# A change to a kernel

A Trainium2 kernel in raw Bass. Each change is traced through the code before it is run; then its result is given, and at the end why.

## The inputs

From the reference program:

~~~python
kernel_name = 'mk_sandwich_d1_jaxref_r8_2a0493'
~~~

The reference program's inputs, by name, type and shape:

~~~text
L0_attn_x: float32 [4, 512, 256]
L0_attn_Wq: float32 [2048, 256]
L0_attn_Wkv: float32 [256, 256]
L0_attn_Wkvh: float32 [32, 256]
L0_attn_Wg: float32 [32, 256]
L0_attn_Wout: float32 [256, 2048]
L0_ffn_router: float32 [256, 8]
L0_ffn_w_up_gate: float32 [8, 256, 352]
L0_ffn_w_down: float32 [8, 176, 256]
L0_ffn_shared_w_up_gate: float32 [256, 1408]
L0_ffn_shared_w_down: float32 [704, 256]
~~~

## The kernel

This version passes the check below. Parts that the changes do not touch are left out, as marked.

~~~python
from contextlib import ExitStack
import numpy as np
import concourse.bass as bass
from concourse import mybir
F32 = mybir.dt.float32
F32R = mybir.dt.float32r
BF16 = mybir.dt.bfloat16
U32 = mybir.dt.uint32
ALU = mybir.AluOpType
ACT = mybir.ActivationFunctionType
AX = mybir.AxisListType
P = 128
EPS = 1e-5
NT = 4
ROW_AT = [0, 128, 384, 768]
COL_AT = [0, 512, 896, 1152]
PACKED = 1280
S_BANKS = [[3], [2, 0], [1]]
PT_BANKS = [[0], [1, 3], [2]]
def s_slot(nt):
    return {3: (0, 0), 2: (1, 0), 0: (1, 384), 1: (2, 0)}[nt]
def pt_slot(mt):
    return {0: (0, 0), 1: (1, 0), 3: (1, 384), 2: (0, 0)}[mt]
def decoder_layer(nc, x, wq, w0, wout, cos_t, sin_t, ident, causal, before, iota8,
                  router, w_up, w_dn, sw_up, sw_dn, out, dims):
    B, SEQ, H, D, E, NE, NS, CAP, HID, SHID = dims
# ... lines 27 to 30 left out
    UNITS = H * B
    H2 = HID - P
    UPW = 3 * P - (P - 64 - H2)
    SCALE = float(1.0 / np.sqrt(D))
# ... lines 35 to 57 left out
    inv_dram = nc.dram_tensor("inverse_sums", [UNITS, SEQ], F32).ap()
# ... lines 59 to 62 left out
    with ExitStack() as ctx:
        def sem(name):
            return ctx.enter_context(nc.semaphore(name))
        ps = [ctx.enter_context(nc.psum_tensor(f"ps{i}", [P, 512], F32)) for i in range(8)]
        ps_qo = ps[0]
        ps_s = [ps[1], ps[2], ps[3]]
        ps_pt = [ps[4], ps[5]]
        ps_acc = [ps[6], ps[7]]
        slab0 = -(-nc.sbuf_base // 32) * 32
        KB = 1024
        SLAB = 207 * KB
        ctx.enter_context(nc.sbuf_tensor("slab", [P, SLAB // 4], F32))
        def place(name, at, shape, dt=F32):
            return nc.alloc_sbuf_tensor_at(name, [P] + list(shape), dt, offset=slab0 + at)
        X_AT, XT_HI, XT_LO, Y_AT = 0, 16 * KB, 32 * KB, 48 * KB
        R1 = 64 * KB
        R2 = R1 + 40 * KB
        PT_AT = R2 + 72 * KB
# ... lines 81 to 94 left out
        q_sw = place("q_sw", Y_AT, [SEQ])
        q_cos = place("q_cos", Y_AT + 2 * KB, [SEQ])
        kh_row = place("kh_row", Y_AT + 4 * KB, [2, SEQ])
        q_hi = place("q_hi", Y_AT + 8 * KB, [2, SEQ], F32R)
        k_hi = place("k_hi", Y_AT + 12 * KB, [2, SEQ], F32R)
        PLAIN = 2
        q_rot = place("q_rot", Y_AT + 8 * KB, [PLAIN, SEQ])
        kh = place("kh", Y_AT + 12 * KB, [PLAIN, SEQ])
# ... lines 103 to 111 left out
        k_lo = place("k_lo", R2 + 44 * KB, [2, SEQ], F32R)
# ... lines 113 to 117 left out
        pt = place("pt", PT_AT, [2, PACKED])
        rope_sb = place("rope_sb", ROPE, [2 * SEQ])
        cos_sb, sin_sb = rope_sb[:, 0:SEQ], rope_sb[:, SEQ:2 * SEQ]
# ... lines 121 to 126 left out
        k_sw = place("k_sw", R2 + 42 * KB, [SEQ])
# ... lines 128 to 153 left out
        def split_view(n, at=0):
# ... lines 155 to 158 left out
        at = R2
# ... lines 160 to 169 left out
        at = R2 + 32 * KB
# ... lines 171 to 189 left out
        vcol = small("vcol", [TPB, B * H])
# ... lines 191 to 207 left out
        id_in, rope_in, consts_in, w0_in = sem("id_in"), sem("rope_in"), sem("consts_in"), sem("w0_in")
# ... lines 209 to 213 left out
        dve_c = sem("dve_c")
        w0_hi_ready, w0_split, rt_hi_ready, consts_made = (
            sem("w0_hi_ready"), sem("w0_split"), sem("rt_hi_ready"), sem("consts_made"))
# ... lines 217 to 236 stand in the diff
        var2_ready, rstd2_ready, std2_ready, shift_ready = (
            sem("var2_ready"), sem("rstd2_ready"), sem("std2_ready"), sem("shift_ready"))
        xn2_ready, out_normed = sem("xn2_ready"), sem("out_normed")
# ... lines 240 to 264 left out
        def head(i):
            return i % H
        def batch(i):
            return i // H
# ... lines 269 to 283 left out
        def xg_src(bank):
            return ps[2][:, 0:EO * P].rearrange("p (o n) -> p o n", o=EO) if bank == 2 else ps[bank][:]
# ... lines 286 to 289 left out
        GATE_BANK, KEY_BANK, VALUE_BANK = [2, 4, 5, 6], [1, 5, 6, 7], [7, 6, 7, 6]
# ... lines 291 to 308 left out
        def scatters_of(b, i):
            at = [route_step(b) + n for n in SCATTER_AT]
            return [m for m in range(2 * TPB) if at[m] == i or (i == UNITS and at[m] >= UNITS)]
        LOGIT_BANK = [None, None, 4, 6]
        TOKEN_AT = [(3, SPARE_AT), (3, SPARE_AT), (6, 0), (7, 0)]
# ... lines 314 to 335 left out
        def _(sp):
# ... lines 337 to 351 left out
                                     wout[d * WCH:(d + 1) * WCH].rearrange("h d e -> d h e")).then_inc(wo_in[d], 16)
            sp.wait_ge(hc_ready, 1)
# ... lines 354 to 361 stand in the diff
            def spread_inverse(i):
                sp.wait_ge(inv_ready, i + 1)
# ... lines 364 to 372 left out
            def load_shared(part):
                for n, a, at, p_, a2, at2, w in RUNS:
                    if p_ == part:
                        wide, wide2 = min(P, SHID - a * P), SHW[part][a2]
                        src = sw_up[n][:, :, 2 * P * a:2 * P * a + 2 * wide].rearrange("p o (k w) -> p o k w", k=2)
                        dst = sw_raw[part][:, :, 2 * P * a2:2 * P * a2 + 2 * wide2].rearrange("p o (k w) -> p o k w", k=2)
                        for o in range(EO):
                            sp.dma_start(dst[:, o, :, at2:at2 + w], src[:, o, :, at:at + w]).then_inc(sw_in, 16)
# ... lines 381 to 385 left out
            for i in range(UNITS):
# ... lines 387 to 392 left out
                if i + 5 < UNITS:
# ... lines 394 to 400 left out
                if i + 2 < UNITS:
                    spread_inverse(i + 2)
            sp.wait_ge(proj_psum, UNITS)
# ... lines 404 to 449 left out
        def _(act):
            act.dma_start(x_sb[:, 2:TPB, :], x_v[0, :, 2:TPB, :]).then_inc(x_in_rest, 16)
# ... lines 452 to 458 stand in the diff
            def normalize_x(b):
                act.wait_ge(xshift_ready, b)
                if b >= 2:
                    act.wait_ge(xt_psum, (b - 1) * EO)
                for t in range(TPB):
                    g = b * TPB + t
                    act.activation(xn[:, b % 2, t, :], x_sb[:, g, :], ACT.Identity, scale=rstd[:, g:g + 1],
                                   bias=shift[:, g:g + 1]).then_inc(xn_ready, 1)
            def head_of(b):
                for o in range(EO):
                    act.wait_ge(xt_psum, b * EO + o + 1)
                    act.copy(xt_hi[:, o, tok(b)], ps[TURN_BANKS[b][o]][:]).then_inc(xt_hi_ready, 1)
            def gates_of(b):
                act.wait_ge(gate_psum, b + 1)
                rows, src = slice(2 * H * b, 2 * H * (b + 1)), ps[GATE_BANK[b]]
                if b:
                    act.copy(kvh_t[rows, :], src[0:2 * H, :])
                    act.copy(f_t[rows, :], src[2 * H:4 * H, :]).then_inc(gate_copied, 1)
                else:
                    act.activation(f_t[rows, :], src[2 * H:4 * H, :], ACT.Sigmoid).then_inc(gate_copied, 1)
            def sigmoids():
# ... lines 480 to 491 stand in the diff
            def head_of_wq(h0, h1):
                act.wait_ge(wq_in[h0 // WCH], 16)
                act.copy(wq_hi[:, h0:h1, :, :].rearrange("p h o d -> p (h o d)"),
                         wq_raw[:, h0:h1, :].rearrange("p h n -> p (h n)")).then_inc(wq_hi_ready, 1)
# ... lines 496 to 507 stand in the diff
                    act.wait_ge(max_ready, 3 * i + (k + 1))
                    if i >= 2:
                        act.wait_ge(pt_psum, 3 * (i - 1))
                    for nt in tiles:
                        bank, at = s_slot(nt)
                        w = P * (nt + 1)
                        ins = act.activation(prob[:, i % 2, ROW_AT[nt]:ROW_AT[nt] + w], ps_s[bank][:, at:at + w], ACT.Exp,
                                             scale=-1.0, bias=neg_max[:, i % 2, nt:nt + 1], accum_out=row_sum[:, i % 2, nt:nt + 1])
                    ins.then_inc(exp_ready, 1)
            def first_turned(i):
                act.wait_ge(pt_psum, 3 * i + 1)
                if i >= 2:
                    act.wait_ge(o_psum, i - 1)
# ... lines 521 to 526 stand in the diff
                    act.wait_ge(s_psum, 3 * (i - 1))
                act.copy(k_hi[:, i % 2, :], kh_row[:, i % 2, :]).then_inc(kh_hi_ready, 1)
            def head_of_queries(i):
                act.wait_ge(q_sum_ready, i + 1 - PLAIN)
                if i >= 2:
                    act.wait_ge(s_psum, 3 * (i - 1))
                act.copy(q_hi[:, i % 2, :], q_sw[:]).then_inc(q_hi_ready, 1)
            def head_of_output(i):
# ... lines 535 to 537 left out
                act.copy(o_hi[:, i % 2, :], o_t[:]).then_inc(o_hi_ready, 1)
            def x_normed(b, tiles=range(TPB)):
                act.wait_ge(shift_ready, b + 1)
                if b == 0:
                    act.wait_ge(kh_scaled, 2 * H - PLAIN)
                elif b == 1:
                    act.wait_ge(rows_known, 1)
                    act.wait_ge(o_psum, 2 * H)
                else:
                    act.wait_ge(q_psum, UNITS)
                for t in tiles:
                    g = b * TPB + t
                    act.activation(xn2_tile(g), x_sb[:, g, :], ACT.Identity, scale=rstd[:, g:g + 1],
                                   bias=shift[:, g:g + 1]).then_inc(xn2_ready, 1)
            def head_of_quarter(b, n):
# ... lines 553 to 555 left out
                act.copy(xt_hi[:, o, at:at + 2 * P], ps_s[SPARE][:, SPARE_AT:SPARE_AT + 2 * P]).then_inc(xt_hi_ready, 1)
            def half_of_logits(b, half):
                act.wait_ge(logit_psum, 2 * b + half + 1)
                act.wait_ge(o_psum, H * (b + 2))
                act.copy(logit_rows[b][0:32, half * 2 * P:(half + 1) * 2 * P], ps_s[SPARE][0:32, SPARE_AT:SPARE_AT + 2 * P]) \
                    .then_inc(logit_copied, 1)
            def turned_head(b):
                for o in range(EO):
                    act.wait_ge(xt_psum, halves(b, o + 1))
                    act.copy(xt_hi[:, o, tok(b)], ps[turn_bank(b, o)][:]).then_inc(xt_hi_ready, 1)
# ... lines 566 to 570 left out
            def logits_copied(g):
                act.wait_ge(logit_psum, logit_parts(g))
                act.copy(logit_rows[g][0:32, :], ps[LOGIT_BANK[g]][0:32, :]).then_inc(logit_copied, 1)
            def factors_as_columns(k):
                act.wait_ge(vcol_psum, k + 1)
                if k:
                    src = ps[5][:].rearrange("p (m b c) -> p m b c", m=TPB, b=B)[:, :, 1:, H:]
                    act.copy(vcol[:, :, H:].rearrange("p m (b h) -> p m b h", b=B - 1), src).then_inc(vcol_ready, 1)
                else:
                    src = ps[6][:, 0:TPB * 2 * H].rearrange("p (m c) -> p m c", m=TPB)[:, :, H:]
                    act.copy(vcol[:, :, 0:H], src).then_inc(vcol_ready, 1)
# ... lines 582 to 584 left out
            act.copy(w0_hi[:], w0_raw[:]).then_inc(w0_hi_ready, 1)
            head_of_wq(0, WCH)
            head_of(0)
# ... lines 588 to 610 stand in the diff
            head_of(3)
            for h in range(WO_FIRST):
# ... lines 613 to 626 stand in the diff
                if i + 3 < UNITS:
                    head_of_keys(i + 3)
                if wq_head(i) is not None:
                    head_of_wq(wq_head(i), wq_head(i) + 1)
                if i == UNITS - 1:
# ... lines 632 to 635 left out
                if i + 2 < UNITS:
                    exps(i + 2, [0])
                if i + 3 < UNITS:
# ... lines 639 to 641 left out
                if i + 2 < UNITS:
                    exps(i + 2, [1, 2])
                if i == UNITS - 2:
                    x_normed(ROUTED)
                head_of_output(i)
                for b, n in routes(i):
                    if 0 <= n < 4:
                        head_of_quarter(b, n)
                    elif 4 <= n < 6:
                        half_of_logits(b, n - 4)
            def first_sum(j):
                for half in range(2):
                    act.wait_ge(sy_psum, 2 * j + half + 1)
                    t = j * TPB + 2 * half
                    act.copy(y_sb[:, t:t + 2, :].rearrange("p t e -> p (t e)"), ps[6 + half][:]).then_inc(sy_taken, 1)
# ... lines 657 to 670 left out
            def expert_head(e):
                for k, (bank, dst) in enumerate(XG_BANKS):
                    act.wait_ge(xg_psum, 3 * e + (k + 1))
                    act.copy(xg_dst(xg_hi, dst), xg_src(bank)).then_inc(xg_hi_ready, 1)
            def expert_steps(e0, last):
                for r in range(2):
# ... lines 677 to 687 left out
                    for k, (t0, n) in enumerate(YO_BANKS):
                        act.wait_ge(yo_psum, 3 * e + (k + 1))
                        act.copy(yo[:, t0:t0 + n, :], ps[6 + k % 2][:, 0:n * E]).then_inc(yo_ready, 1)
            def down_head(e, r):
                act.wait_ge(dn_in[r], 8 * (e - r) + 16)
                act.copy(dn_hi, dn_sb[:, r, 0, :])
                act.copy(dn2_both[0:LO, :], dn_sb[0:LO, r, 1, :])
                act.copy(dn2_both[LO:LO + H2, :], dn_sb[0:H2, r, 1, :]).then_inc(dn_hi_ready, 1)
# ... lines 696 to 701 left out
            for n, (t0, t1) in enumerate(LAST_LN):
# ... lines 703 to 707 left out
                for t in range(t0, t1):
                    act.activation(y_sb[:, t, :], y_sb[:, t, :], ACT.Identity, scale=rstd[:, t:t + 1],
                                   bias=out_shift[:, t:t + 1]).then_inc(out_normed, 1)
        @block.tensor
        def _(pe):
            pe.wait_ge(id_in, 16)
            def turn_x(b):
# ... lines 715 to 718 left out
                if b == 3:
                    pe.wait_ge(k_cos_ready, 3)
# ... lines 721 to 729 left out
            def gates(b):
                pe.wait_ge(w0_split, 1)
                pe.wait_ge(xt_lo_ready, (b + 1) * EO)
                if b == 2:
                    pe.wait_ge(k_cos_ready, 2)
                project_rows(ps[GATE_BANK[b]][:], slice(2 * P, 3 * P), b).then_inc(gate_psum, 1)
            def keys(b):
# ... lines 737 to 739 left out
                project_rows(ps[KEY_BANK[b]][:], slice(0, P), b).then_inc(k_psum, 1)
# ... lines 741 to 748 left out
            def turn_factors(k):
                pe.wait_ge(hc_ready, k + 1)
                bank, n = (5, 2 * H * B) if k else (6, 2 * H)
                if not k:
                    pe.wait_ge(v_ready, 2)
                for mt in range(TPB):
                    ins = pe.transpose(ps[bank][:, mt * n:(mt + 1) * n], hc_t[0:n, mt * P:(mt + 1) * P], id_f[0:n, 0:n])
# ... lines 756 to 762 stand in the diff
                if i < H:
                    pe.wait_ge(wq_ready, wq_part(i) + 1)
                h, b = head(i), batch(i)
                three_pass(pe, ps_qo[:], lambda o: wq_hi[:, h, o, :], lambda o: wq_lo[:, h, o, :],
# ... lines 767 to 773 stand in the diff
                    if i:
                        pe.wait_ge(exp_ready, 3 * (i - 1) + (k + 1))
                    for nt in tiles:
                        bank, at = s_slot(nt)
                        w = P * (nt + 1)
                        qs = slice(nt * P, (nt + 1) * P)
                        passes = ((q_rot, kh),) if i < PLAIN else ((q_hi, k_hi), (q_hi, k_lo), (q_lo, k_hi))
                        for j, (q_, k_) in enumerate(passes):
                            ins = pe.matmul(ps_s[bank][:, at:at + w], q_[:, r, qs], k_[:, r, 0:w],
                                            start=(nt == tiles[0] and j == 0),
                                            stop=(nt == tiles[-1] and j == len(passes) - 1))
                    ins.then_inc(s_psum, 1)
            def turn_probs(i, groups):
                pe.wait_ge(exp_ready, 3 * i + 3)
                for k in groups:
                    if k == 0 and i:
# ... lines 790 to 795 stand in the diff
                        pe.wait_ge(pt_first_ready, i + 1)
                    for mt in PT_BANKS[k]:
                        bank, at = pt_slot(mt)
                        for nt in range(mt, NT):
                            src = ROW_AT[nt] + mt * P
                            dst = at + (nt - mt) * P
                            ins = pe.transpose(ps_pt[bank][:, dst:dst + P], prob[:, i % 2, src:src + P], id_f[:])
# ... lines 803 to 815 stand in the diff
                                        start=(mt == 0), stop=(mt == PT_BANKS[-1][-1]))
                ins.then_inc(o_psum, 1)
            def gather_output(i):
                h, b, r = head(i), batch(i), i % 2
# ... lines 820 to 832 left out
            def turn(b):
                pe.wait_ge(xn2_ready, (b + 1) * TPB)
                if b == ROUTED:
                    pe.wait_ge(exp_ready, 3 * UNITS)
# ... lines 837 to 853 left out
            def spare_free(i):
                for b, n in routes(i):
                    if 0 < n <= 4:
                        pe.wait_ge(xt_lo_ready, quarters(b, n))
                    elif 4 < n <= 6:
                        pe.wait_ge(logit_copied, 2 * b + n - 4)
                    elif n == TURN_LOGITS + 1:
                        pe.wait_ge(token_taken, b + 1)
                    elif n == POSITIONS + 1:
                        pe.wait_ge(pos_taken, b + 1)
            def route_piece(i):
                spare_free(i)
                for b, n in routes(i):
                    if 0 <= n < 10 and i + 2 < UNITS:
# ... lines 868 to 870 left out
                    elif 4 <= n < 6:
                        half_of_logits(b, n - 4)
                    elif n == TURN_LOGITS:
                        turn_logits(b)
                    elif n == POSITIONS:
# ... lines 876 to 880 left out
            def turn_logits(g):
                pe.wait_ge(logit_copied, logit_parts(g))
                bank, at = TOKEN_AT[g]
                for t in range(TPB):
                    ins = pe.transpose(ps[bank][:, at + t * 32:at + (t + 1) * 32], logit_rows[g][0:32, t * P:(t + 1) * P],
# ... lines 886 to 902 left out
            pe.wait_ge(k_cos_ready, 1)
# ... lines 904 to 920 left out
            for i in range(UNITS):
                if i:
                    turn_probs(i, [0, 1])
                if i + 2 < UNITS:
# ... lines 925 to 927 left out
                if i + 2 < UNITS:
                    scores(i + 2, [2])
                if i == UNITS - 1:
# ... lines 931 to 934 left out
                if i == 1:
                    pe.wait_ge(v_ready, B)
                    pe.wait_ge(k_cos_ready, B)
                if i:
                    gather_output(i - 1)
                if i + 4 < UNITS:
                    queries(i + 4)
            gather_output(UNITS - 1)
# ... lines 943 to 1050 left out
        def _(dve):
# ... lines 1052 to 1063 left out
            def stats_of_x(b):
# ... lines 1065 to 1073 left out
                if b:
                    done(ins)
                    dve.tensor_scalar(neg_mean[:, ts], mv[:, ts, 0], -1.0, None, ALU.mult)
# ... lines 1077 to 1079 left out
            def normalize_first():
                dve.wait_ge(std_ready, 1)
                done(dve.reciprocal(rstd[:, 0:TPB], std[:, 0:TPB]))
                for t in range(TPB):
                    dve.tensor_scalar(xn[:, 0, t, :], x_sb[:, t, :], mv[:, t, 0:1], rstd[:, t:t + 1],
                                      ALU.subtract, ALU.mult).then_inc(xn_ready, 1)
            def rest_of(b):
                for o in range(EO):
# ... lines 1088 to 1097 stand in the diff
                n = 2 * H * B if k else 2 * H
                dve.wait_ge(f_ready, 1) if k else dve.wait_ge(gate_copied, 1)
                dve.memset(fcum_t[0:n, 0:1], 1.0)
                done(dve.tensor_tensor_scan(fcum_t[0:n, 1:SEQ], f_t[0:n, 0:SEQ - 1], ones_t[0:n, 0:SEQ - 1], 1.0,
                                            ALU.mult, ALU.mult))
            def scaled_gates(k):
                n = 2 * H * B if k else 2 * H
                done(dve.tensor_tensor(kvh_t[0:n, :], kvh_t[0:n, :] if k else ps[GATE_BANK[0]][0:n, :], fcum_t[0:n, :], ALU.mult))
            def sums_of_gates(k):
                n = 2 * H * B if k else 2 * H
                if k:
# ... lines 1109 to 1116 stand in the diff
                    dve.wait_ge(s_psum, 3 * i + (k + 1))
                    for nt in S_BANKS[k]:
                        bank, at = s_slot(nt)
                        s_ = ps_s[bank][:, at:at + P * (nt + 1)]
# ... lines 1121 to 1142 stand in the diff
                if i:
                    dve.wait_ge(o_lo_ready, i)
                dve.tensor_tensor(o_t[:], ps_qo[:], inv_row[:, i % 2, :], ALU.mult).then_inc(o_ready, 1)
# ... lines 1146 to 1152 left out
            def rest_of_wo(h):
                dve.wait_ge(wo_hi_ready, h + 1)
                dve.tensor_tensor(wo_lo[:, h, :], wo_raw[:, h, :], wo_hi[:, h, :].bitcast(F32), ALU.subtract) \
# ... lines 1156 to 1160 left out
            def tile_stats(t0, t1, src):
                for t in range(t0, t1):
                    ins = dve.bn_stats(stats[:, t, :], src(t))
# ... lines 1164 to 1175 left out
            def normalize_y(b, t):
                dve.wait_ge(rstd2_ready, 2 * b + 1)
                g = b * TPB + t
                dve.tensor_scalar(y_tile(b, t), y_tile(b, t), mv[:, g, 0:1], rstd[:, g:g + 1],
                                  ALU.subtract, ALU.mult).then_inc(y_n_ready, 1)
# ... lines 1181 to 1183 left out
            def shift_of(ts, shift):
                dve.scalar_tensor_tensor(shift[:, ts], mv[:, ts, 0], -1.0, rstd[:, ts], ALU.mult, ALU.mult) \
# ... lines 1186 to 1189 left out
            def rest_of_turned(b):
                for o in range(EO):
                    dve.wait_ge(xt_hi_ready, halves(b, o + 1))
                    dve.tensor_tensor(xt_lo[:, o, tok(b)], ps[turn_bank(b, o)][:], xt_hi[:, o, tok(b)].bitcast(F32),
                                      ALU.subtract).then_inc(xt_lo_ready, 1)
            def split_shared(n):
# ... lines 1196 to 1199 left out
                dve.tensor_tensor(sw_lo, sw_raw[n], sw_hi.bitcast(F32), ALU.subtract).then_inc(sw_split, 1)
            def first_scaled_keys(i):
                dve.wait_ge(kh_row_in[i], 16)
                dve.wait_ge(kt_ready, 1)
                dve.tensor_tensor(kh[:, i, :], kt[:, tok(0)], kh_row[:, i, :], ALU.mult).then_inc(kh_ready, 1)
            def rest_of_quarter(b, n):
# ... lines 1206 to 1208 left out
                dve.tensor_tensor(xt_lo[:, o, at:at + 2 * P], ps_s[SPARE][:, SPARE_AT:SPARE_AT + 2 * P],
                                  xt_hi[:, o, at:at + 2 * P].bitcast(F32), ALU.subtract).then_inc(xt_lo_ready, 1)
            def best_experts(g):
                logit, top, top_at = tables[g][0:3]
                dve.wait_ge(token_psum, g + 1)
                bank, at = TOKEN_AT[g]
                turned = ps[bank][:, at:at + TPB * 32].rearrange("p (t c) -> p t c", t=TPB)
# ... lines 1216 to 1223 left out
            def choose(g):
                logit, top, top_at, top_f, oh = tables[g][0:5]
                ins = dve.tensor_tensor(gap[:, group_tiles(g)], top[:, :, 1], top[:, :, 0], ALU.subtract)
# ... lines 1227 to 1234 left out
                ins = dve.tensor_tensor_scan(counts[g][:].rearrange("p e t -> p (e t)"),
                                             same_expert[:].rearrange("p e t -> p (e t)"),
                                             chosen[g][:].rearrange("p e t -> p (e t)"), 0.0, ALU.mult, ALU.add)
# ... lines 1238 to 1242 left out
            def find_slots(g):
# ... lines 1244 to 1249 left out
                for k in range(2):
                    ins = dve.tensor_tensor(pos_oh[:, k, :, :], oh[:, k, :, :], pos_sb[:], ALU.mult)
# ... lines 1252 to 1254 left out
                dve.scalar_tensor_tensor(slot[:], expert_of, float(CAP), pos[:, :, ts], ALU.mult, ALU.add)
                done(dve.tensor_scalar(keep[:, :, ts], pos[:, :, ts], float(CAP), None, ALU.is_lt))
                done(dve.scalar_tensor_tensor(slot_in[:], keep[:, :, ts], -SKIP, slot[:], ALU.mult, ALU.add))
                dve.tensor_scalar(at_in[:, :, ts], slot_in[:], SKIP, None, ALU.add).then_inc(slots_ready, 1)
                done(dve.tensor_scalar(pos[:, :, ts], pos[:, :, ts], float(CAP - 1), None, ALU.min))
                dve.scalar_tensor_tensor(at_out[:, :, ts], expert_of, float(CAP), pos[:, :, ts], ALU.mult, ALU.add) \
                    .then_inc(rows_known, 1)
            stats_of_x(0)
            normalize_first()
# ... lines 1264 to 1288 stand in the diff
            for h in range(WO_FIRST):
                rest_of_wo(h)
            for i in range(UNITS):
# ... lines 1292 to 1297 left out
                if i + 1 < UNITS:
# ... lines 1299 to 1313 left out
                for b, n in routes(i):
                    if 1 <= n < 5:
                        rest_of_quarter(b, n - 1)
                    elif n == TURN_LOGITS + 1:
                        if b:
                            dve.wait_ge(kh_scaled, 3 * H - PLAIN)
                        best_experts(b)
                    elif n == TURN_LOGITS + 2:
                        choose(b)
                    elif n == POSITIONS + 1:
                        find_slots(b)
# ... lines 1325 to 1346 stand in the diff
                for i in tiles:
                    w, n = SHW[j // B][i], SHG[j // B][i]
# ... lines 1349 to 1351 left out
                    dve.tensor_tensor(s_hid[0:w, j % 2, i, :], s_sg[0:w, i, :], ups, ALU.mult).then_inc(s_hid_ready, 1)
# ... lines 1353 to 1389 left out
            done(dve.tensor_tensor(cw[:, 1, :], cw[:, 0, :], egap[:], ALU.mult))
            done(dve.tensor_tensor(cw[:], cw[:], keep[:], ALU.mult))
            def expert_rest(e):
                for k, (bank, o) in enumerate(XG_BANKS):
                    dve.wait_ge(xg_hi_ready, 3 * e + (k + 1))
                    dve.tensor_tensor(xg_dst(xg_lo, o), xg_src(bank), xg_dst(xg_hi, o).bitcast(F32),
                                      ALU.subtract).then_inc(xg_ready, 1)
            def expert_steps(e0, last):
                for r in range(2):
                    e = e0 + r
                    for c in range(2):
# ... lines 1401 to 1404 left out
                        dve.tensor_tensor(hid[:, c, :], sg[:, c, :], ps[4][:, 0:HC], ALU.mult).then_inc(gu_free, 1)
# ... lines 1406 to 1408 left out
                        dve.tensor_tensor(hid_lo[:, cs], hid[:, c, :], hid_hi[:, cs].bitcast(F32),
                                          ALU.subtract).then_inc(hid_ready, 1)
                        dve.wait_ge(silu_ready, 2 * m + 2)
                        dve.tensor_tensor(hid2[0:H2, c, :], sg2[0:H2, c, :], ps[5][64:64 + H2, 0:HC],
                                          ALU.mult).then_inc(gu_free, 1)
# ... lines 1414 to 1416 left out
                        dve.tensor_tensor(hid2_both[LO:LO + H2, cs], hid2[0:H2, c, :],
                                          hid2_both[0:H2, cs].bitcast(F32), ALU.subtract).then_inc(hid_ready, 1)
# ... lines 1419 to 1429 left out
            def routed_sum(pair):
                for k in range(2):
                    for t in range(2 * pair, 2 * pair + 2):
# ... lines 1433 to 1436 left out
                        dve.scalar_tensor_tensor(y_sb[:, t, :], got[:, g % GR, :], cw[:, k, t:t + 1], y_sb[:, t, :],
                                                 ALU.mult, ALU.add).then_inc(got_used, 1)
# ... lines 1439 to 1472 left out
        def _(pool):
# ... lines 1474 to 1476 left out
            pool.tensor_tensor(w0_lo[:], w0_raw[:], w0_hi[:].bitcast(F32), ALU.subtract).then_inc(w0_split, 1)
            def rest_of_wq(h0, h1):
                pool.wait_ge(wq_hi_ready, wq_part(h0) + 1)
                hs = slice(h0, h1)
                pool.tensor_tensor(wq_lo[:, hs, :, :].rearrange("p h o d -> p (h o d)"),
                                   wq_raw[:, hs, :].rearrange("p h n -> p (h n)"),
                                   wq_hi[:, hs, :, :].bitcast(F32).rearrange("p h o d -> p (h o d)"),
                                   ALU.subtract).then_inc(wq_ready, 1)
            def inverse_std(b):
# ... lines 1486 to 1489 left out
                pool.tensor_tensor(shift[:, ts], neg_mean[:, ts], rstd[:, ts], ALU.mult).then_inc(xshift_ready, 1)
            def constants():
# ... lines 1492 to 1494 left out
                pool.wait_ge(rt_hi_ready, 1)
                pool.tensor_tensor(rt_lo[:], rt_raw[:], rt_hi[:].bitcast(F32), ALU.subtract)
# ... lines 1497 to 1510 stand in the diff
                if i < PLAIN:
                    pool.tensor_tensor(q_rot[:, i, :], q_cos[:], q_sw[:], ALU.add).then_inc(q_ready, 1)
                else:
                    pool.tensor_tensor(q_sw[:], q_cos[:], q_sw[:], ALU.add).then_inc(q_sum_ready, 1)
            def rest_of_queries(i):
# ... lines 1516 to 1521 stand in the diff
                    .then_inc(kh_scaled, 1)
            def rest_of_output(i):
                pool.wait_ge(o_hi_ready, i + 1)
                pool.tensor_tensor(o_lo[:, i % 2, :], o_t[:], o_hi[:, i % 2, :].bitcast(F32), ALU.subtract) \
# ... lines 1526 to 1544 left out
                    if m == 0 and b == 0:
                        pool.wait_ge(slots_cleared, 8 * 16)
                    scatter(b, m)
# ... lines 1548 to 1565 stand in the diff
            for i in range(UNITS):
                if i:
# ... lines 1568 to 1575 stand in the diff
                for b in range(B - 1):
                    n = i - back_step(b)
                    if n == 2 or n == 9:
                        inverse_std2(b, n // 9)
                    if n == 5 or n == 7:
                        add_y(b, n // 7)
                for b in range(ROUTED):
                    scatters(b, i)
                if i + 3 < UNITS:
# ... lines 1585 to 1587 left out
            rest_of_output(UNITS - 1)
            for b in range(ROUTED):
                scatters(b, UNITS)
# ... lines 1591 to 1597 left out
            def split_up(e, r, first):
# ... lines 1599 to 1604 left out
                pool.tensor_tensor(lo, up_raw[:, r, :, :], hi.bitcast(F32), ALU.subtract).then_inc(up_ready, 1)
            def rest_of_down(e, r):
                pool.wait_ge(dn_hi_ready, e + 1)
                pool.tensor_tensor(dn_lo, dn_sb[:, r, 0, :], dn_hi.bitcast(F32), ALU.subtract)
                pool.tensor_tensor(dn2_lo[0:H2, :], dn_sb[0:H2, r, 1, :], dn2_both[0:H2, :].bitcast(F32),
                                   ALU.subtract).then_inc(dn_ready, 1)
# ... lines 1611 to 1631 left out
def kernel(**inputs):
# ... lines 1633 to 1639 left out
    B, SEQ, E = x.shape
    D = wkv.shape[0] // 2
    H = wq.shape[0] // D
# ... lines 1643 to 1670 left out
    arrays = {
# ... lines 1672 to 1676 left out
        "sin_t": _np.concatenate([-sin, sin]).astype(f32),
# ... lines 1678 to 1694 left out
~~~

## The check

Each version is built for the chip and then run in the instruction-level simulator with its race detector on. The run must end, and the outputs must be finite and agree with the reference within bounds. A version can fail by a data race, a semaphore race, a deadlock, NaN or inf, wrong values, a read of memory that it has not written, or a refusal by the build. The simulator fills memory that was never written with NaN and refuses most reads of bytes that still belong to an earlier tile. The race detector takes semaphore waits and drains, with what follows from them, as order. Queue order serves between TensorE's matmuls and transposes, except in the row-tile case below; on another engine it does not order a compute instruction's write after an earlier compute instruction's read, whatever the distance. It also counts as data races, when nothing orders them, two engines on one PSUM bank and 32-partition quadrant, reads included; two matmuls from different row tiles of one tiling mode into one bank and quadrant; and two Pool instructions in which different Q7 cores both read or both write the same 16 partitions, the cores being counted from each operand's start partition. A wait on an engine's compute instruction covers its earlier compute instructions. Most reads of SBUF or PSUM bytes last written under another tensor's name are refused, padding included.

## Change 1, to the kernel above

~~~diff
--- before.py
+++ after.py
@@ -217,20 +217,22 @@
         var_ready, std_ready, xn_ready = sem("var_ready"), sem("std_ready"), sem("xn_ready")
         rstd_ready, xshift_ready = sem("rstd_ready"), sem("xshift_ready")
         xt_psum, xt_hi_ready, xt_lo_ready = sem("xt_psum"), sem("xt_hi_ready"), sem("xt_lo_ready")
-        k_psum, k_swapped, k_cos_ready, k_sin_ready, kt_ready = (
-            sem("k_psum"), sem("k_swapped"), sem("k_cos_ready"), sem("k_sin_ready"), sem("kt_ready"))
+        k_psum, k_cos_ready, k_sin_ready, kt_ready = (
+            sem("k_psum"), sem("k_cos_ready"), sem("k_sin_ready"), sem("kt_ready"))
         gate_psum, gate_copied, v_psum = sem("gate_psum"), sem("gate_copied"), sem("v_psum")
         v_ready = sem("v_ready")
         f_ready, hc_ready, vcol_psum, vcol_ready = sem("f_ready"), sem("hc_ready"), sem("vcol_psum"), sem("vcol_ready")
         wq_hi_ready, wq_ready, wo_hi_ready, wo_ready = (
             sem("wq_hi_ready"), sem("wq_ready"), sem("wo_hi_ready"), sem("wo_ready"))
-        q_psum, q_swapped, q_cos_ready, q_sin_ready, q_sum_ready, q_hi_ready, q_ready = (
-            sem("q_psum"), sem("q_swapped"), sem("q_cos_ready"), sem("q_sin_ready"), sem("q_sum_ready"),
+        q_psum, q_cos_ready, q_sin_ready, q_sum_ready, q_hi_ready, q_ready = (
+            sem("q_psum"), sem("q_cos_ready"), sem("q_sin_ready"), sem("q_sum_ready"),
             sem("q_hi_ready"), sem("q_ready"))
-        kh_scaled, kh_hi_ready, kh_ready = sem("kh_scaled"), sem("kh_hi_ready"), sem("kh_ready")
+        kh_scaled, kh_hi_ready, kh_ready, k_lo_ready = (
+            sem("kh_scaled"), sem("kh_hi_ready"), sem("kh_ready"), sem("k_lo_ready"))
         s_psum, max_ready, exp_ready, inv_ready = sem("s_psum"), sem("max_ready"), sem("exp_ready"), sem("inv_ready")
         inv_stored, inv_row_in = ([sem(f"{n}{r}") for r in range(2)] for n in ("inv_stored", "inv_row_in"))
-        pt_psum, pt_first_ready, pt_rest_ready = sem("pt_psum"), sem("pt_first_ready"), sem("pt_rest_ready")
+        pt_psum, pt_first_ready, pt_second_ready, pt_rest_ready = (
+            sem("pt_psum"), sem("pt_first_ready"), sem("pt_second_ready"), sem("pt_rest_ready"))
         o_psum, o_ready, o_hi_ready, o_lo_ready = sem("o_psum"), sem("o_ready"), sem("o_hi_ready"), sem("o_lo_ready")
         proj_psum, y_taken = sem("proj_psum"), sem("y_taken")
         y_n_ready, x2_ready = sem("y_n_ready"), sem("x2_ready")
@@ -354,8 +356,10 @@
             sp.dma_start(kvh_dram[0:2 * H, :], hc_t[0:2 * H, :]).then_inc(kvh_stored, 16)
             sp.wait_ge(kvh_stored, 16)
             def load_kh_row(i):
-                if i >= 2:
+                if 2 <= i < 2 + PLAIN:
                     sp.wait_ge(kh_ready, i - 1)
+                elif i >= 2 + PLAIN:
+                    sp.wait_ge(k_lo_ready, i - 1 - PLAIN)
                 row = batch(i) * 2 * H + head(i)
                 sp.dma_start(kh_row[:, i % 2, :], kvh_dram[row:row + 1, :].to_broadcast([P, SEQ])) \
                     .then_inc(kh_row_in[i % 2], 16)
@@ -452,7 +456,8 @@
             act.dma_start(wq_raw[:, 0:WCH, :].rearrange("p h (o d) -> p h o d", o=EO),
                           wq[0:WCH].rearrange("h p o d -> p h o d")).then_inc(wq_in[0], 16)
             act.dma_start(cos_sb, cos_t).then_inc(rope_in, 16)
-            act.dma_start(sin_sb, sin_t).then_inc(rope_in, 16)
+            act.dma_start(sin_sb[0:64, :], sin_t[64:P, :]).then_inc(rope_in, 16)
+            act.dma_start(sin_sb[64:P, :], sin_t[0:64, :]).then_inc(rope_in, 16)
             def std_of_first():
                 act.wait_ge(var_ready, 1)
                 act.activation(std[:, 0:TPB], mv[:, 0:TPB, 1], ACT.Sqrt, bias=eps_sb[:, 0:1]).then_inc(std_ready, 1)
@@ -480,12 +485,6 @@
                 act.wait_ge(gate_copied, B)
                 act.wait_ge(hc_ready, 1)
                 act.activation(f_t, f_t, ACT.Sigmoid).then_inc(f_ready, 1)
-            def swapped_keys(b):
-                act.wait_ge(k_psum, b + 1)
-                if b:
-                    act.wait_ge(kt_ready, b)
-                act.mul(k_sw[0:64, :], ps[KEY_BANK[b]][64:128, :], -SCALE)
-                act.mul(k_sw[64:128, :], ps[KEY_BANK[b]][0:64, :], -SCALE).then_inc(k_swapped, 1)
             def values_of(b):
                 act.wait_ge(v_psum, b + 1)
                 act.copy(vp[:, b * TPB:(b + 1) * TPB, :], ps[VALUE_BANK[b]][:]).then_inc(v_ready, 1)
@@ -496,12 +495,6 @@
             def head_of_wo(h):
                 act.wait_ge(wo_in[h // WCH], 16)
                 act.copy(wo_hi[:, h, :], wo_raw[:, h, :]).then_inc(wo_hi_ready, 1)
-            def swap_q(i):
-                act.wait_ge(q_psum, i + 1)
-                if i:
-                    act.wait_ge(q_ready, i)
-                act.copy(q_sw[0:64, :], ps_qo[64:128, :])
-                act.copy(q_sw[64:128, :], ps_qo[0:64, :]).then_inc(q_swapped, 1)
             def exps(i, groups=range(3)):
                 for k in groups:
                     tiles = S_BANKS[k]
@@ -521,6 +514,13 @@
                 col = batch(i) * H + head(i)
                 act.activation(pt[:, i % 2, COL_AT[0]:COL_AT[0] + SEQ], ps_pt[0][:], ACT.Copy,
                                scale=vcol[:, 0, col:col + 1]).then_inc(pt_first_ready, 1)
+            def second_turned(i):
+                mt = PT_BANKS[1][0]
+                bank, at = pt_slot(mt)
+                w, col = SEQ - mt * P, batch(i) * H + head(i)
+                act.wait_ge(pt_psum, 3 * i + 2)
+                act.activation(pt[:, i % 2, COL_AT[mt]:COL_AT[mt] + w], ps_pt[bank][:, at:at + w], ACT.Copy,
+                               scale=vcol[:, mt, col:col + 1]).then_inc(pt_second_ready, 1)
             def head_of_keys(i):
                 act.wait_ge(kh_scaled, i + 1 - PLAIN)
                 if i >= 2:
@@ -588,23 +588,17 @@
             gates_of(0)
             act.activation(neg_max[:, 0, 1:2], eps_sb[:, 0:1], ACT.Exp)
             normalize_x(1)
-            swapped_keys(0)
             head_of(1)
             values_of(0)
-            swap_q(0)
             gates_of(1)
             normalize_x(2)
-            swapped_keys(1)
             values_of(1)
-            swap_q(1)
             factors_as_columns(0)
             head_of(2)
             head_of_wq(WCH, 2 * WCH)
             exps(0)
-            swap_q(2)
             normalize_x(3)
             gates_of(2)
-            swapped_keys(2)
             head_of_keys(2)
             head_of_queries(2)
             values_of(2)
@@ -613,14 +607,12 @@
                 head_of_wo(h)
             exps(1)
             for i in range(UNITS):
-                if i + 3 < UNITS:
-                    swap_q(i + 3)
                 first_turned(i)
+                second_turned(i)
                 if i and wo_head(i - 1) is not None:
                     head_of_wo(wo_head(i - 1))
                 if i == 0:
                     gates_of(B - 1)
-                    swapped_keys(B - 1)
                     values_of(B - 1)
                 if i == 2:
                     sigmoids()
@@ -756,7 +748,7 @@
                 ins.then_inc(vcol_psum, 1)
             def queries(i):
                 if i:
-                    pe.wait_ge(q_swapped, i)
+                    pe.wait_ge(q_sin_ready, i)
                     pe.wait_ge(q_cos_ready, i)
                 if i >= 4:
                     pe.wait_ge(o_ready, i - 3)
@@ -767,7 +759,7 @@
                            lambda o: xt_hi[:, o, tok(b)], lambda o: xt_lo[:, o, tok(b)]).then_inc(q_psum, 1)
             def scores(i, groups=range(3)):
                 pe.wait_ge(q_ready, i + 1)
-                pe.wait_ge(kh_ready, i + 1)
+                pe.wait_ge(kh_ready, i + 1) if i < PLAIN else pe.wait_ge(k_lo_ready, i + 1 - PLAIN)
                 r = i % 2
                 for k in groups:
                     tiles = S_BANKS[k]
@@ -790,6 +782,7 @@
                         pe.wait_ge(pt_rest_ready, 2 * i)
                     if k == 1 and i:
                         pe.wait_ge(pt_rest_ready, 2 * i - 1)
+                        pe.wait_ge(pt_second_ready, i)
                     if k == 1 and i == FACTOR_STEP + 1:
                         pe.wait_ge(vcol_ready, 2)
                     if k == 2:
@@ -803,13 +796,15 @@
                     ins.then_inc(pt_psum, 1)
             def weigh_values(i):
                 n = min(i + 4, UNITS)
-                pe.wait_ge(q_swapped, n)
+                pe.wait_ge(q_sin_ready, n)
                 pe.wait_ge(q_cos_ready, n)
                 if i:
                     pe.wait_ge(o_ready, i)
                 b = batch(i)
                 for k, tiles in enumerate(PT_BANKS):
                     pe.wait_ge(pt_rest_ready, 2 * i + k) if k else pe.wait_ge(pt_first_ready, i + 1)
+                    if k == 1:
+                        pe.wait_ge(pt_second_ready, i + 1)
                     for mt in tiles:
                         cols = slice(COL_AT[mt], COL_AT[mt] + SEQ - mt * P)
                         ins = pe.matmul(ps_qo[:, mt * P:SEQ], vp[:, b * TPB + mt, :], pt[:, i % 2, cols],
@@ -1088,10 +1083,14 @@
                     dve.wait_ge(xt_hi_ready, b * EO + o + 1)
                     dve.tensor_tensor(xt_lo[:, o, tok(b)], ps[TURN_BANKS[b][o]][:],
                                       xt_hi[:, o, tok(b)].bitcast(F32), ALU.subtract).then_inc(xt_lo_ready, 1)
-            def cos_of_keys(b):
+            def rope_products_of_keys(b):
                 if b:
                     dve.wait_ge(kt_ready, b)
-                dve.wait_ge(k_swapped, b + 1)
+                dve.wait_ge(k_psum, b + 1)
+                src = ps[KEY_BANK[b]]
+                dve.scalar_tensor_tensor(k_sw[0:64, :], src[64:P, :], -SCALE, sin_sb[64:P, :], ALU.mult, ALU.mult)
+                dve.scalar_tensor_tensor(k_sw[64:P, :], src[0:64, :], -SCALE, sin_sb[0:64, :], ALU.mult, ALU.mult) \
+                    .then_inc(k_sin_ready, 1)
                 dve.scalar_tensor_tensor(k_cos[:], ps[KEY_BANK[b]][:], -SCALE, cos_sb, ALU.mult, ALU.mult) \
                     .then_inc(k_cos_ready, 1)
             def products_of_gates(k):
@@ -1109,8 +1108,12 @@
                     dve.wait_ge(vcol_ready, 1)
                     dve.wait_ge(kvh_stored, 16)
                 dve.tensor_tensor_scan(hc_t[0:n, :], ones_t[0:n, :], kvh_t[0:n, :], 0.0, ALU.mult, ALU.add).then_inc(hc_ready, 1)
-            def cos_q(i):
-                dve.wait_ge(q_swapped, i + 1)
+            def rope_products(i):
+                dve.wait_ge(q_psum, i + 1)
+                if i:
+                    dve.wait_ge(q_ready, i)
+                dve.tensor_tensor(q_sw[0:64, :], ps_qo[64:P, :], sin_sb[64:P, :], ALU.mult)
+                dve.tensor_tensor(q_sw[64:P, :], ps_qo[0:64, :], sin_sb[0:64, :], ALU.mult).then_inc(q_sin_ready, 1)
                 dve.tensor_tensor(q_cos[:], ps_qo[:], cos_sb, ALU.mult).then_inc(q_cos_ready, 1)
             def maxima(i, groups=range(3)):
                 for k in groups:
@@ -1121,22 +1124,15 @@
                         ins = dve.tensor_tensor_reduce(s_, s_, causal_row[:, (NT - 1 - nt) * P:], 1.0, BIG, ALU.add, ALU.min,
                                                        neg_max[:, i % 2, nt:nt + 1])
                     ins.then_inc(max_ready, 1)
-            def rest_turned(i):
-                col = batch(i) * H + head(i)
+            def rest_turned(i, k):
+                mt, col = PT_BANKS[k][-1], batch(i) * H + head(i)
                 if i >= 2:
                     dve.wait_ge(o_psum, i - 1)
-                for k in (1, 2):
-                    dve.wait_ge(pt_psum, 3 * i + (k + 1))
-                    for mt in PT_BANKS[k]:
-                        bank, at = pt_slot(mt)
-                        w = SEQ - mt * P
-                        ins = dve.tensor_scalar(pt[:, i % 2, COL_AT[mt]:COL_AT[mt] + w], ps_pt[bank][:, at:at + w],
-                                                vcol[:, mt, col:col + 1], None, ALU.mult)
-                    ins.then_inc(pt_rest_ready, 1)
-            def rest_of_keys(i):
-                dve.wait_ge(kh_hi_ready, i + 1 - PLAIN)
-                dve.tensor_tensor(k_lo[:, i % 2, :], kh_row[:, i % 2, :], k_hi[:, i % 2, :].bitcast(F32), ALU.subtract) \
-                    .then_inc(kh_ready, 1)
+                dve.wait_ge(pt_psum, 3 * i + (k + 1))
+                bank, at = pt_slot(mt)
+                w = SEQ - mt * P
+                dve.tensor_scalar(pt[:, i % 2, COL_AT[mt]:COL_AT[mt] + w], ps_pt[bank][:, at:at + w],
+                                  vcol[:, mt, col:col + 1], None, ALU.mult).then_inc(pt_rest_ready, 1)
             def divide_output(i):
                 dve.wait_ge(o_psum, i + 1)
                 dve.wait_ge(inv_row_in[i % 2], 16 * (i // 2 + 1))
@@ -1264,25 +1260,24 @@
             rest_of(0)
             stats_of_x(1)
             products_of_gates(0)
-            dve.wait_ge(rope_in, 32)
+            dve.wait_ge(rope_in, 48)
             scaled_gates(0)
             sums_of_gates(0)
-            cos_of_keys(0)
+            rope_products_of_keys(0)
             rest_of(1)
-            cos_q(0)
+            rope_products(0)
             stats_of_x(2)
             first_scaled_keys(0)
-            cos_of_keys(1)
+            rope_products_of_keys(1)
             stats_of_x(3)
             dve.wait_ge(consts_made, 1)
             maxima(0)
-            cos_q(1)
+            rope_products(1)
             first_scaled_keys(1)
             rest_of(2)
-            cos_q(2)
-            cos_of_keys(2)
+            rope_products(2)
+            rope_products_of_keys(2)
             inverses(0)
-            rest_of_keys(2)
             maxima(1)
             rest_of(3)
             dve.wait_ge(vcol_ready, 1)
@@ -1325,22 +1320,23 @@
                 if i > 1 and wo_head(i - 2) is not None:
                     rest_of_wo(wo_head(i - 2))
                 if i + 3 < UNITS:
-                    cos_q(i + 3)
-                rest_turned(i)
+                    rope_products(i + 3)
+                rest_turned(i, 1)
                 if i == 0:
-                    cos_of_keys(B - 1)
+                    rope_products_of_keys(B - 1)
                 if i + 2 < UNITS:
-                    maxima(i + 2)
+                    maxima(i + 2, [0])
+                rest_turned(i, 2)
+                if i + 2 < UNITS:
+                    maxima(i + 2, [1, 2])
                 if i == UNITS - 1:
                     rest_of_turned(ROUTED)
                 divide_output(i)
                 if i == 0:
                     dve.wait_ge(kt_ready, B)
-                if i + 3 < UNITS:
-                    rest_of_keys(i + 3)
                 if i == UNITS - 3:
                     dve.wait_ge(q_psum, UNITS)
-                    dve.wait_ge(kh_ready, UNITS)
+                    dve.wait_ge(k_lo_ready, UNITS - PLAIN)
                     dve.wait_ge(scattered[0], 2 * TPB * 16)
                     split_shared(0)
             def shared_hidden(j, tiles=range(SH)):
@@ -1497,14 +1493,9 @@
                 pool.memset(causal_row[:, 0:SEQ - P], 0.0)
                 pool.tensor_scalar(causal_row[:, SEQ - P:], causal_f[:], -1.0, None, ALU.mult).then_inc(consts_made, 1)
             def roped_keys(b):
-                pool.wait_ge(k_swapped, b + 1)
-                pool.tensor_tensor(k_sw[:], k_sw[:], sin_sb, ALU.mult).then_inc(k_sin_ready, 1)
                 pool.wait_ge(k_sin_ready, b + 1)
                 pool.wait_ge(k_cos_ready, b + 1)
                 pool.tensor_tensor(kt[:, tok(b)], k_cos[:], k_sw[:], ALU.add).then_inc(kt_ready, 1)
-            def sin_q(i):
-                pool.wait_ge(q_swapped, i + 1)
-                pool.tensor_tensor(q_sw[:], q_sw[:], sin_sb, ALU.mult).then_inc(q_sin_ready, 1)
             def rotate(i):
                 pool.wait_ge(q_cos_ready, i + 1)
                 pool.wait_ge(q_sin_ready, i + 1)
@@ -1516,6 +1507,10 @@
                 pool.wait_ge(q_hi_ready, i + 1 - PLAIN)
                 pool.tensor_tensor(q_lo[:, i % 2, :], q_sw[:], q_hi[:, i % 2, :].bitcast(F32), ALU.subtract) \
                     .then_inc(q_ready, 1)
+            def rest_of_keys(i):
+                pool.wait_ge(kh_hi_ready, i + 1 - PLAIN)
+                pool.tensor_tensor(k_lo[:, i % 2, :], kh_row[:, i % 2, :], k_hi[:, i % 2, :].bitcast(F32), ALU.subtract) \
+                    .then_inc(k_lo_ready, 1)
             def scale_keys(i):
                 pool.wait_ge(kh_row_in[i % 2], 16 * (i // 2 + 1))
                 pool.tensor_tensor(kh_row[:, i % 2, :], kt[:, tok(batch(i))], kh_row[:, i % 2, :], ALU.mult) \
@@ -1548,18 +1543,15 @@
             inverse_std(1)
             rest_of_wq(0, WCH)
             constants()
-            pool.wait_ge(rope_in, 32)
             roped_keys(0)
-            sin_q(0)
             rotate(0)
             inverse_std(2)
             roped_keys(1)
             inverse_std(3)
-            sin_q(1)
             rotate(1)
             scale_keys(2)
-            sin_q(2)
             rotate(2)
+            rest_of_keys(2)
             rest_of_wq(WCH, 2 * WCH)
             roped_keys(2)
             rest_of_queries(2)
@@ -1568,8 +1560,8 @@
                     rest_of_output(i - 1)
                 if i + 3 < UNITS:
                     scale_keys(i + 3)
-                    sin_q(i + 3)
                     rotate(i + 3)
+                    rest_of_keys(i + 3)
                 if i == 0:
                     roped_keys(B - 1)
                     pool.wait_ge(kt_ready, B)
~~~

### Trace

1. Hunks in order.
- Semaphores: `k_swapped` and `q_swapped` go; `k_lo_ready` and `pt_second_ready` come.
- SP: `load_kh_row` waits on `k_lo_ready` from i = 4.
- ACT queue: `sin_sb` is loaded as two swapped halves, so `rope_in` reaches 48.
- ACT: `swapped_keys` and `swap_q` are removed with their calls; `second_turned` is added, reading `ps_pt[1]`.
- PE: `queries` and `weigh_values` wait on `q_sin_ready`; `scores` waits on `k_lo_ready`; `turn_probs` and `weigh_values` also wait on `pt_second_ready`.
- DVE: `rope_products_of_keys` and `rope_products` now make the sine products from PSUM; `rest_turned(i, k)` handles one tile; `rest_of_keys` leaves; the `maxima` calls are split.
- Pool: the sine multiplies go and `rest_of_keys` arrives.

2. Semaphore names. Two are dropped and two added. The printed hunks replace each `q_swapped` and `k_swapped` use. Any use inside unprinted lines cannot be seen.

3. Sine table. `sin_sb[64:P]` holds `sin_t[0:64]`, and `q_sw[0:64] = ps_qo[64:P] * sin_sb[64:P]`. That equals the old `q_sw[0:64] = ps_qo[64:] ; * sin_t[0:64]`. The other half is the mirror image. For keys the factor -SCALE is kept in the `scalar_tensor_tensor`. The values agree. The three loads total 48, and `dve.wait_ge(rope_in, 48)` precedes the first product. Pool no longer reads the table, so its removed wait leaves no reader bare.

4. Legality of the sine products. Each takes one PSUM input and one SBUF input, both starting at partition 64 or both at 0. The Trainium skill's VectorE rule bars two PSUM tensor inputs, and its hang rule concerns two SBUF inputs in different quadrants; neither is met. The outputs are fp32 in SBUF.

5. WAR on `q_sw` and `q_cos`. Can `rope_products(3)` overwrite `q_sw` while ACT or Pool reads it? It waits `q_ready` >= 3. The third increment is `rest_of_queries(2)`, after `wait_ge(q_hi_ready, 1)`, which follows ACT's copy. For i = 1, `q_ready` >= 1 is `rotate(0)`. Closed. For keys, `dve.wait_ge(kt_ready, b)` covers both Pool reads in `roped_keys(b-1)`.

6. `ps_qo` release. `queries(i)` waits `q_sin_ready` >= i and `q_cos_ready` >= i. The sin increment sits on the second half product, whose wait covers the first half too. The bank is then read by DVE alone before PE rewrites it. Closed.

7. `kh_row` reuse. `load_kh_row(4)` waits `k_lo_ready` >= 1, which is `rest_of_keys(2)`. That Pool instruction waited `kh_hi_ready` >= 1, so ACT's read is covered as well. `load_kh_row(2)` and `load_kh_row(3)` wait `kh_ready` >= 1 and 2, from `first_scaled_keys(0)` and `first_scaled_keys(1)`. The final DVE wait `k_lo_ready >= UNITS - PLAIN` equals the number of `rest_of_keys` calls, 2..UNITS-1.

8. WAR on `k_lo`. Can Pool's `rest_of_keys(4)` write slot 0 while `scores(2)` reads it? `head_of_keys(4)` waits `s_psum >= 9`, which is `scores(2)` finished, and Pool then waits `kh_hi_ready` >= 3. The order carries through.

9. Deadlock around the Pool move. Pool before the loop runs `scale_keys(2)`, `rotate(2)`, `rest_of_keys(2)`, then `rest_of_queries(2)`. ACT's `head_of_keys(2)` needs `kh_scaled` 1, already issued by Pool, and ACT before it runs `gates_of(2)`, which needs gate 2. PE's gate 2 needs `k_cos_ready` 2 and `xt_lo_ready` from `rest_of(2)`, neither of which needs Pool beyond `rest_of_keys(2)`. In the loop at i = 0, `rest_of_keys(3)` precedes `roped_keys(B-1)`. ACT reaches `head_of_keys(3)` after gates and values of batch 3; no printed wait there asks for `kt_ready` 4. No cycle is seen, though some PE lines are left out.

10. The turned probabilities. `PT_BANKS = [[0], [1, 3], [2]]`; `pt_slot(1) = (1, 0)` and `pt_slot(3) = (1, 384)`. `ps_pt[1]` is `ps[5]`. So `second_turned(i)` on ACT reads `ps[5][:, 0:384]`, and `rest_turned(i, 1)` takes `mt = PT_BANKS[1][-1] = 3` and reads `ps[5][:, 384:512]` on DVE. Both cover all four quadrants of one bank. What orders the two reads?
- ACT: `wait_ge(pt_psum, 3 * i + 2)`, after `first_turned(i)` with `pt_psum >= 3i+1` and `o_psum >= i-1`.
- DVE: `wait_ge(pt_psum, 3 * i + 2)`, with `o_psum >= i-1` for i >= 2.
Both are released by the same PE increment. DVE never waits on `pt_second_ready`; in the printed code only PE does. ACT never waits on `pt_rest_ready` before its read.

11. Could an indirect chain order them? At i = 0, `rope_products(3)` ahead of the DVE read waits `q_psum` >= 4 and `q_ready` >= 3. `q_ready` 3 needs ACT's `head_of_queries(2)`, which precedes `second_turned(0)` on ACT, so it does not cover that read. At a middle trip i = 5, `q_ready` >= 8 needs `head_of_queries(7)`, issued in ACT's trip 4, again before `second_turned(5)`. Exponentials ahead of the DVE read are at most those of unit i+1, also from the earlier ACT trip; `exps(i+2)` comes after `second_turned(i)` and depends on `maxima(i+2)`, placed after `rest_turned(i, 1)`. In the other direction ACT's read depends on `exps(i+1)`, hence `maxima(i+1)`, from DVE's earlier trip. At i = UNITS-1 the rope call is absent and the two waits stand bare. DVE lines 1292-1313 are unprinted and unchanged. They cannot name the new semaphore `pt_second_ready`.

12. The Trainium skill's PSUM page says that ScalarE and VectorE reading one bank and quadrant together collide, even on disjoint columns. Before the change DVE alone read both tiles of this bank. The third group, `ps_pt[0]` with mt = 2, is written only after `pt_first_ready >= i+1`, so that bank stays apart.

13. The writes to `pt` are disjoint: COL_AT 512..895 and 1152..1279. PE waits for both `pt_second_ready` and `pt_rest_ready`, so its own reads and rewrites are ordered. Values would be right if no collision occurred. The one fault found is the ACT and DVE pair on `ps[5]`, present in every unit from the first. The forecast is a PSUM bank conflict reported as a data race.

Verdict before the run: it fails with a data race (chance of passing: 4 in 100).

### Result

The version failed with a data race.

~~~text
PsumBankConflict: PSUM bank conflict (core 0): DVE READ(ps5) and the earlier Activation READ(ps5) both use PSUM bank 5, partitions 0-31, and nothing orders them: the earlier instruction is Activation instruction #54 and engine DVE is only synchronized with Activation instructions through #52.
Prior Instruction I-906 : ACT Activation wait:S[pt_psum]>=2 out=[dt.float32@pt_76_set+512:[[2560, 128], [1, 384]]] in=[dt.float32@ps5_set:[[512, 128], [1, 384]], 0, dt.float32@vcol_163_set+64:[[256, 128], [1, 1]], 0] func=ActivationFunctionType.Copy  update:S[pt_second_ready]++1
Current Instruction I-8588 : DVE TensorScalarPtr wait:S[pt_psum]>=2 out=[dt.float32@pt_76_set+1152:[[2560, 128], [1, 128]]] in=[dt.float32@ps5_set+384:[[512, 128], [1, 128]], dt.float32@vcol_163_set+192:[[256, 128], [1, 1]]] op0=AluOpType.mult reverse0=False op1=AluOpType.bypass reverse1=False apply_transpose=False is_tensor_scalar_addr=False is_scalar_tensor_tensor=False is_tensor_tensor_scan=False negate_second_output=False  update:S[pt_rest_ready]++1
~~~

## Trying a fix

Step 10 found it: Activation I-906 is `second_turned(0)` reading 384 columns of `ps5`; DVE I-8588 is `rest_turned(0, 1)` reading 128 more. Both wait only for `pt_psum` >= 2. DVE must wait for ACT's `pt_second_ready`; the existing PE waits then protect the next unit.

~~~diff
--- before.py
+++ after.py
@@ -1130,4 +1130,6 @@
                     dve.wait_ge(o_psum, i - 1)
                 dve.wait_ge(pt_psum, 3 * i + (k + 1))
+                if k == 1:
+                    dve.wait_ge(pt_second_ready, i + 1)
                 bank, at = pt_slot(mt)
                 w = SEQ - mt * P
~~~

`pt_second_ready` reaches i + 1 when ACT's read of unit i ends, so the DVE read follows it. PE rewrites the bank only after `pt_rest_ready` and `pt_second_ready`, which orders the next ACT read. ACT's printed waits before `second_turned(i)` need only earlier DVE trips, so no cycle is seen. The remaining risk is a fault hidden behind the first, such as a left-out overlap with `k_lo` or the moved `rest_of_keys`. Chance of passing: 83 in 100.

The patched version failed with a data race.

~~~text
RaceCondition: Single-core race (core 0)
WRITE(k_lo_70) without proper synchronization with prior op WRITE(k_cos_87) which is DVE instruction #111, but this WRITE is only synchronized with DVE instructions through #107.
Prior Instruction I-8594 : DVE TensorScalarPtr out=[dt.float32@k_cos_87_set:[[512, 128], [1, 512]]] in=[dt.float32@ps7_set:[[512, 128], [1, 512]], -0.08838834764831843, dt.float32@rope_sb_77_set:[[1024, 128], [1, 512]]] op0=AluOpType.mult reverse0=False op1=AluOpType.mult reverse1=False apply_transpose=False is_tensor_scalar_addr=False is_scalar_tensor_tensor=True is_tensor_tensor_scan=False negate_second_output=False  update:S[k_cos_ready]++1
[cut]
~~~

### A second try, on top of the first

The bank conflict is gone; another fault that it hid shows, one that step 9's order check missed. Prior I-8594, DVE #111, writes `k_cos` from `ps7`: `KEY_BANK[3]`, so `rope_products_of_keys(B - 1)` in trip 0. The current instruction is cut, but a `k_lo` write is `rest_of_keys` on Pool, here most likely unit 3. The two tensors share bytes; `k_cos`'s place is left out, likely slot 1. Before the change, DVE's `wait_ge(kt_ready, B)` stood ahead of `rest_of_keys(3)`. The change moved that call to Pool ahead of `roped_keys(B - 1)`, which still has to read `k_cos`. A wait alone there would deadlock, since Pool itself makes that `kt_ready`. The call belongs after Pool's own `wait_ge(kt_ready, B)`.

~~~diff
--- before.py
+++ after.py
@@ -1564,8 +1564,9 @@
                     scale_keys(i + 3)
                     rotate(i + 3)
-                    rest_of_keys(i + 3)
                 if i == 0:
                     roped_keys(B - 1)
                     pool.wait_ge(kt_ready, B)
+                if i + 3 < UNITS:
+                    rest_of_keys(i + 3)
                 for b in range(B - 1):
                     n = i - back_step(b)
~~~

`roped_keys(B - 1)` waits for `k_cos_ready` 4, and `kt_ready` 4 marks its read of `k_cos` done, so the `k_lo` write follows both. The run had already executed the last `k_cos` write before this `k_lo` write, so the new order should close no cycle. Later trips keep their order, and `k_lo_ready` keeps its counts. What weighs against it is another overlap or a stale `kh_ready` wait in left-out lines. Chance of passing: 84 in 100.

The patched version passed the check.

The pass confirms both orders in the simulator; the version was not run on a chip. The patches cure both faults; the second moves only `rest_of_keys(3)` past other work, which bears out the unit that the cut message left open. They give up the overlap of the two `ps5` reads, and in trip 0 `rest_of_keys(3)` now follows `roped_keys(B - 1)`. In the first try, "PE rewrites the bank only after" the two waits goes beyond the printed lines: `turn_factors(1)` also writes bank 5, from a left-out call site.

## Why change 1 failed

The deciding rule for the first fault is printed with the check: two engines on one PSUM bank and quadrant, reads included, need an order, and disjoint columns do not help. Before the change the DVE alone drained that bank's turned tiles.

A chip would be harmed if the reads overlap, and their common release invites that. The PSUM page measured ScalarE and VectorE reads of one bank and quadrant raising `PSUM_COLLISION`, status 1004, mostly with wrong data, on disjoint columns too.

The second rule is that tensors sharing bytes need the last reader of the old contents to finish before the new write. Without that order either write can destroy the other's data: the cosine products before `roped_keys` adds them, or the low half of the keys before `scores` reads it.

The trace in hindsight. The forecast was right about the first fault, and for the right cause. Step 10 decided it; step 11 ruled out indirect order and step 12 gave the rule. The message settles step 11 for unit 0 only, since later units of that version were not run.

The trace missed the second fault. Step 9 noted that `rest_of_keys(3)` precedes `roped_keys(B - 1)` but asked only about deadlock, and step 8 checked `k_lo` against PE's reads alone. Step 13's claim that values would be right without a collision is therefore false: `k_lo` and `k_cos` share bytes, and the two writes had no order.

The patched version leaves the rope and `kh_row` logic of steps 3 to 7 as it is, and its pass speaks for that logic. It changes the Pool order examined in step 9, so the pass is no evidence for the order that the step accepted.

To carry over. When tiles drained by one engine are split between two, map each tile to its PSUM bank and quadrant: two tiles that share a bank and a quadrant need one reader engine or an order between the two reads, even on disjoint columns. When a call moves to another engine, list the waits that stood ahead of it on the old one, and check which tensors share bytes with what it writes.
